# Linear-attention phase: norm sums of K moved to another PSUM bank, and the projections, gate and value scaling reordered across TensorE, ScalarE and VectorE

A Trainium2 kernel in raw Bass, reviewed for correctness before it was run.

## The reference

~~~python
import numpy as np
import jax
import jax.numpy as jnp
def _softmax(x, axis=-1):
    return jax.nn.softmax(x, axis=axis)
def _gelu(x):
    return jax.nn.gelu(x, approximate=True)
def _silu(x):
    return jax.nn.silu(x)
def _sigmoid(x):
    return jax.nn.sigmoid(x)
def _layernorm(x, axis=-1, eps=1e-05):
    m = jnp.mean(x, axis=axis, keepdims=True)
    v = jnp.var(x, axis=axis, keepdims=True)
    return (x - m) / jnp.sqrt(v + eps)
def _scatter_add(tgt, idx, src, axis=0):
    return tgt.at[idx].add(src)
def _segment_sum(src, seg, n):
    return jax.ops.segment_sum(src, seg, n)
kernel_name = 'mk_perceiver_d1_seqx_r4_ddf743'
def setup_inputs(seed: int=0):
    np.random.seed(seed)
    _w = jnp.asarray
    def _rec_inputs():
        import jax
        import jax.numpy as jnp
        _rk = jax.random.key(seed)
        x = -0.0003929 + 0.9999 * jax.random.normal(jax.random.fold_in(_rk, 1), (8, 64, 512), jnp.float32)
        _lenS = 64 - jax.random.randint(jax.random.fold_in(_rk, 7), (8,), 0, max(1, 64 // 4) + 1, jnp.int32)
        _lenS2 = 256 - jax.random.randint(jax.random.fold_in(_rk, 8), (8,), 0, max(1, 256 // 4) + 1, jnp.int32)
        _ctx_1024P = jax.random.normal(jax.random.fold_in(_rk, 11), (8, 16, 256), jnp.float32)
        _ctx_1024c = jax.random.dirichlet(jax.random.fold_in(_rk, 511), 0.3 * jnp.ones((16,), jnp.float32), (8, 256))
        _ctx_1024t = jnp.einsum('bsk,bkd->bsd', _ctx_1024c, _ctx_1024P)
        _ctx_1024t = _ctx_1024t * jax.lax.rsqrt(jnp.mean(jnp.square(_ctx_1024t)) + 1e-12) * 0.953939
        ctx_1024 = 0.000227908 + 0.99994 * (_ctx_1024t + 0.3 * jax.random.normal(jax.random.fold_in(_rk, 611), (8, 256, 256), jnp.float32))
        return (x, ctx_1024)
    x, ctx_1024 = _rec_inputs()
    def _L0_xattn_setup():
        import jax, jax.numpy as jnp
        import numpy as np
        EPS = 1e-05
        def rmsnorm(x, g, eps=EPS):
            var = jnp.mean(jnp.square(x), axis=-1, keepdims=True)
            return x * jax.lax.rsqrt(var + eps) * g
        key = jax.random.key(seed)
        ks = jax.random.split(key, 8)
        B, Sq, Skv = (2, 1024, 128)
        dim, cdim, H, D = (512, 256, 16, 128)
        inner = H * D
        s = lambda f: 1.0 / np.sqrt(f)
        return {'hidden_states': jax.random.normal(ks[0], (B, Sq, dim), jnp.float32), 'encoder_hidden_states': jax.random.normal(ks[1], (B, Skv, cdim), jnp.float32), 'Wq': jax.random.normal(ks[2], (dim, inner), jnp.float32) * s(dim), 'Wk': jax.random.normal(ks[3], (cdim, inner), jnp.float32) * s(cdim), 'Wv': jax.random.normal(ks[4], (cdim, inner), jnp.float32) * s(cdim), 'Wo': jax.random.normal(ks[5], (inner, dim), jnp.float32) * s(inner), 'gq': jnp.ones((D,), jnp.float32), 'gk': jnp.ones((D,), jnp.float32)}
    _L0_xattn_all = _L0_xattn_setup()
    _L0_xattn_in = {k: v for k, v in _L0_xattn_all.items() if k in ('Wq', 'Wk', 'Wv', 'Wo', 'gq', 'gk')}
    del _L0_xattn_all
    def _L0_attn_setup():
        import jax, jax.numpy as jnp
        import numpy as np
        NH = 16
        D = 128
        C = 64
        EPS = 1e-12
        def _l2norm(x):
            n = jnp.linalg.norm(x, axis=-1, keepdims=True)
            return x / jnp.maximum(n, EPS)
        key = jax.random.key(seed)
        ks = jax.random.split(key, 12)
        B, L, H = (4, 1024, 512)
        std = 0.02
        f32 = jnp.float32
        inp = {'hidden_states': jax.random.normal(ks[0], (B, L, H), f32), 'q_w': jax.random.normal(ks[1], (NH * D, H), f32) * std, 'q_b': jnp.zeros((NH * D,), f32), 'k_w': jax.random.normal(ks[2], (NH * D, H), f32) * std, 'k_b': jnp.zeros((NH * D,), f32), 'v_w': jax.random.normal(ks[3], (NH * D, H), f32) * std, 'v_b': jnp.zeros((NH * D,), f32), 'a_w': jax.random.normal(ks[4], (NH, H), f32) * std, 'a_b': jnp.zeros((NH,), f32), 'b_w': jax.random.normal(ks[5], (NH, H), f32) * std, 'b_b': jnp.zeros((NH,), f32), 'og_w': jax.random.normal(ks[6], (NH * D, H), f32) * std, 'o_w': jax.random.normal(ks[7], (H, NH * D), f32) * std, 'o_b': jnp.zeros((H,), f32)}
        return inp
    _L0_attn_all = _L0_attn_setup()
    _L0_attn_in = {k: v for k, v in _L0_attn_all.items() if k in ('q_w', 'q_b', 'k_w', 'k_b', 'v_w', 'v_b', 'a_w', 'a_b', 'b_w', 'b_b', 'og_w', 'o_w', 'o_b')}
    del _L0_attn_all
    def _L0_ffn_setup():
        import jax, jax.numpy as jnp
        import numpy as np
        from jax import lax
        DIM = 512
        INTER = 352
        N_EXPERTS = 32
        TOP_K = 6
        N_SHARED = 2
        CAPACITY = 512
        ROUTE_SCALE = 1.0
        def _gate(xf, gate_w):
            logits = xf @ gate_w.T
            scores = jax.nn.softmax(logits.astype(jnp.float32), axis=-1)
            top_w, top_i = lax.top_k(scores, TOP_K)
            return ((top_w * ROUTE_SCALE).astype(xf.dtype), top_i)
        def _moe(xf, gate_w, w1, w2, w3):
            T, D = xf.shape
            E, CAP = (N_EXPERTS, CAPACITY)
            top_w, top_i = _gate(xf, gate_w)
            e_flat = top_i.reshape(-1)
            t_flat = jnp.repeat(jnp.arange(T), TOP_K)
            w_flat = top_w.reshape(-1)
            order = jnp.argsort(e_flat)
            e_s, t_s, w_s = (e_flat[order], t_flat[order], w_flat[order])
            counts = jnp.zeros((E,), jnp.int32).at[e_s].add(1)
            starts = jnp.concatenate([jnp.zeros((1,), jnp.int32), jnp.cumsum(counts)[:-1]])
            pos = jnp.arange(T * TOP_K, dtype=jnp.int32) - starts[e_s]
            valid = pos < CAP
            buf_idx = jnp.where(valid, e_s * CAP + pos, E * CAP)
            xbuf = jnp.zeros((E * CAP + 1, D), xf.dtype).at[buf_idx].set(xf[t_s])
            xb = xbuf[:E * CAP].reshape(E, CAP, D)
            h = jax.nn.silu(jnp.einsum('ecd,edi->eci', xb, w1)) * jnp.einsum('ecd,edi->eci', xb, w3)
            ob = jnp.einsum('eci,eid->ecd', h, w2).reshape(E * CAP, D)
            ob = jnp.concatenate([ob, jnp.zeros((1, D), ob.dtype)], axis=0)
            y_pairs = ob[buf_idx] * w_s[:, None]
            y = jnp.zeros((T, D), xf.dtype).at[t_s].add(y_pairs)
            return y
        key = jax.random.key(seed)
        ks = jax.random.split(key, 9)
        B, S = (4, 512)
        si = INTER * N_SHARED
        inputs = {'x': jax.random.normal(ks[0], (B, S, DIM), jnp.float32), 'gate_w': jax.random.normal(ks[1], (N_EXPERTS, DIM), jnp.float32), 'w1': jax.random.normal(ks[2], (N_EXPERTS, DIM, INTER), jnp.float32) * DIM ** (-0.5), 'w2': jax.random.normal(ks[3], (N_EXPERTS, INTER, DIM), jnp.float32) * INTER ** (-0.5), 'w3': jax.random.normal(ks[4], (N_EXPERTS, DIM, INTER), jnp.float32) * DIM ** (-0.5), 'sw1': jax.random.normal(ks[5], (DIM, si), jnp.float32) * DIM ** (-0.5), 'sw2': jax.random.normal(ks[6], (si, DIM), jnp.float32) * si ** (-0.5), 'sw3': jax.random.normal(ks[7], (DIM, si), jnp.float32) * DIM ** (-0.5)}
        return inputs
    _L0_ffn_all = _L0_ffn_setup()
    _L0_ffn_in = {k: v for k, v in _L0_ffn_all.items() if k in ('gate_w', 'w1', 'w2', 'w3', 'sw1', 'sw2', 'sw3')}
    del _L0_ffn_all
    return {'x': x, 'ctx_1024': ctx_1024, 'L0_xattn_Wq': _L0_xattn_in['Wq'], 'L0_xattn_Wk': _L0_xattn_in['Wk'], 'L0_xattn_Wv': _L0_xattn_in['Wv'], 'L0_xattn_Wo': _L0_xattn_in['Wo'], 'L0_xattn_gq': _L0_xattn_in['gq'], 'L0_xattn_gk': _L0_xattn_in['gk'], 'L0_attn_q_w': _L0_attn_in['q_w'], 'L0_attn_q_b': _L0_attn_in['q_b'], 'L0_attn_k_w': _L0_attn_in['k_w'], 'L0_attn_k_b': _L0_attn_in['k_b'], 'L0_attn_v_w': _L0_attn_in['v_w'], 'L0_attn_v_b': _L0_attn_in['v_b'], 'L0_attn_a_w': _L0_attn_in['a_w'], 'L0_attn_a_b': _L0_attn_in['a_b'], 'L0_attn_b_w': _L0_attn_in['b_w'], 'L0_attn_b_b': _L0_attn_in['b_b'], 'L0_attn_og_w': _L0_attn_in['og_w'], 'L0_attn_o_w': _L0_attn_in['o_w'], 'L0_attn_o_b': _L0_attn_in['o_b'], 'L0_ffn_gate_w': _L0_ffn_in['gate_w'], 'L0_ffn_w1': _L0_ffn_in['w1'], 'L0_ffn_w2': _L0_ffn_in['w2'], 'L0_ffn_w3': _L0_ffn_in['w3'], 'L0_ffn_sw1': _L0_ffn_in['sw1'], 'L0_ffn_sw2': _L0_ffn_in['sw2'], 'L0_ffn_sw3': _L0_ffn_in['sw3']}
def reference(x, ctx_1024, L0_xattn_Wq, L0_xattn_Wk, L0_xattn_Wv, L0_xattn_Wo, L0_xattn_gq, L0_xattn_gk, L0_attn_q_w, L0_attn_q_b, L0_attn_k_w, L0_attn_k_b, L0_attn_v_w, L0_attn_v_b, L0_attn_a_w, L0_attn_a_b, L0_attn_b_w, L0_attn_b_b, L0_attn_og_w, L0_attn_o_w, L0_attn_o_b, L0_ffn_gate_w, L0_ffn_w1, L0_ffn_w2, L0_ffn_w3, L0_ffn_sw1, L0_ffn_sw2, L0_ffn_sw3):
    import jax
    import jax.numpy as jnp
    def _L0_xattn_ref(hidden_states, encoder_hidden_states, Wq, Wk, Wv, Wo, gq, gk):
        import jax, jax.numpy as jnp
        import numpy as np
        EPS = 1e-05
        def rmsnorm(x, g, eps=EPS):
            var = jnp.mean(jnp.square(x), axis=-1, keepdims=True)
            return x * jax.lax.rsqrt(var + eps) * g
        B, Sq, _ = hidden_states.shape
        Skv = encoder_hidden_states.shape[1]
        D = gq.shape[0]
        H = Wq.shape[1] // D
        scale = 1.0 / np.sqrt(D)
        q = (hidden_states @ Wq).reshape(B, Sq, H, D)
        k = (encoder_hidden_states @ Wk).reshape(B, Skv, H, D)
        v = (encoder_hidden_states @ Wv).reshape(B, Skv, H, D)
        q = rmsnorm(q, gq)
        k = rmsnorm(k, gk)
        scores = jnp.einsum('bqhd,bkhd->bhqk', q, k) * scale
        attn = jax.nn.softmax(scores, axis=-1)
        out = jnp.einsum('bhqk,bkhd->bqhd', attn, v)
        out = out.reshape(B, Sq, H * D)
        return out @ Wo
    def _L0_attn_ref(hidden_states, q_w, q_b, k_w, k_b, v_w, v_b, a_w, a_b, b_w, b_b, og_w, o_w, o_b):
        import jax, jax.numpy as jnp
        import numpy as np
        NH = 16
        D = 128
        C = 64
        EPS = 1e-12
        def _l2norm(x):
            n = jnp.linalg.norm(x, axis=-1, keepdims=True)
            return x / jnp.maximum(n, EPS)
        B, L, H = hidden_states.shape
        nh, d, c = (NH, D, C)
        hs = hidden_states
        q = (hs @ q_w.T + q_b).reshape(B, L, nh, d)
        k = (hs @ k_w.T + k_b).reshape(B, L, nh, d)
        v = (hs @ v_w.T + v_b).reshape(B, L, nh, d)
        beta = jax.nn.softplus(hs @ b_w.T + b_b)
        scale = float(d) ** 0.5
        qn = _l2norm(q / scale)
        kn = _l2norm(k / scale)
        gv = beta[..., None] * v
        nchunks = L // c
        def to_chunks(x):
            return x.reshape(B, nchunks, c, nh, d).transpose(0, 1, 3, 2, 4)
        qc, kc, gvc = (to_chunks(qn), to_chunks(kn), to_chunks(gv))
        attn = jnp.einsum('bnhid,bnhjd->bnhij', qc, kc)
        pos = jnp.arange(c, dtype=jnp.float32)
        dist = jnp.clip(pos[None, :] - pos[:, None], 0.0, None)
        decay = jnp.exp(-0.1 * dist)
        causal = pos[None, :] <= pos[:, None]
        mask = jnp.where(causal, decay, 0.0)
        out = jnp.einsum('bnhij,bnhjd->bnhid', attn * mask, gvc)
        out = out.transpose(0, 1, 3, 2, 4).reshape(B, L, nh * d)
        gate = jax.nn.silu(hs @ og_w.T)
        out = out * gate
        return out @ o_w.T + o_b
    def _L0_ffn_ref(x, gate_w, w1, w2, w3, sw1, sw2, sw3):
        import jax, jax.numpy as jnp
        import numpy as np
        from jax import lax
        DIM = 512
        INTER = 352
        N_EXPERTS = 32
        TOP_K = 6
        N_SHARED = 2
        CAPACITY = 512
        ROUTE_SCALE = 1.0
        def _gate(xf, gate_w):
            logits = xf @ gate_w.T
            scores = jax.nn.softmax(logits.astype(jnp.float32), axis=-1)
            top_w, top_i = lax.top_k(scores, TOP_K)
            return ((top_w * ROUTE_SCALE).astype(xf.dtype), top_i)
        def _moe(xf, gate_w, w1, w2, w3):
            T, D = xf.shape
            E, CAP = (N_EXPERTS, CAPACITY)
            top_w, top_i = _gate(xf, gate_w)
            e_flat = top_i.reshape(-1)
            t_flat = jnp.repeat(jnp.arange(T), TOP_K)
            w_flat = top_w.reshape(-1)
            order = jnp.argsort(e_flat)
            e_s, t_s, w_s = (e_flat[order], t_flat[order], w_flat[order])
            counts = jnp.zeros((E,), jnp.int32).at[e_s].add(1)
            starts = jnp.concatenate([jnp.zeros((1,), jnp.int32), jnp.cumsum(counts)[:-1]])
            pos = jnp.arange(T * TOP_K, dtype=jnp.int32) - starts[e_s]
            valid = pos < CAP
            buf_idx = jnp.where(valid, e_s * CAP + pos, E * CAP)
            xbuf = jnp.zeros((E * CAP + 1, D), xf.dtype).at[buf_idx].set(xf[t_s])
            xb = xbuf[:E * CAP].reshape(E, CAP, D)
            h = jax.nn.silu(jnp.einsum('ecd,edi->eci', xb, w1)) * jnp.einsum('ecd,edi->eci', xb, w3)
            ob = jnp.einsum('eci,eid->ecd', h, w2).reshape(E * CAP, D)
            ob = jnp.concatenate([ob, jnp.zeros((1, D), ob.dtype)], axis=0)
            y_pairs = ob[buf_idx] * w_s[:, None]
            y = jnp.zeros((T, D), xf.dtype).at[t_s].add(y_pairs)
            return y
        shape = x.shape
        xf = x.reshape(-1, DIM)
        y = _moe(xf, gate_w, w1, w2, w3)
        shared = jax.nn.silu(xf @ sw1) * (xf @ sw3) @ sw2
        return (y + shared).reshape(shape)
    x = x + _L0_xattn_ref(_layernorm(x, axis=-1), ctx_1024, L0_xattn_Wq, L0_xattn_Wk, L0_xattn_Wv, L0_xattn_Wo, L0_xattn_gq, L0_xattn_gk)
    x = x + _L0_attn_ref(_layernorm(x, axis=-1), L0_attn_q_w, L0_attn_q_b, L0_attn_k_w, L0_attn_k_b, L0_attn_v_w, L0_attn_v_b, L0_attn_a_w, L0_attn_a_b, L0_attn_b_w, L0_attn_b_b, L0_attn_og_w, L0_attn_o_w, L0_attn_o_b)
    x = x + _L0_ffn_ref(_layernorm(x, axis=-1), L0_ffn_gate_w, L0_ffn_w1, L0_ffn_w2, L0_ffn_w3, L0_ffn_sw1, L0_ffn_sw2, L0_ffn_sw3)
    return x
_drawn_inputs = setup_inputs
def setup_inputs(seed=0):
    import zlib
    import numpy as np
    out = dict(_drawn_inputs(seed))
    spreads = {'L0_xattn_gq': (1.0, 0.2),
     'L0_xattn_gk': (1.0, 0.2),
     'L0_attn_q_b': (0.0, 0.356),
     'L0_attn_k_b': (0.0, 0.1),
     'L0_attn_v_b': (0.0, 0.1),
     'L0_attn_a_b': (0.0, 0.1),
     'L0_attn_b_b': (0.0, 0.8),
     'L0_attn_o_b': (0.0, 0.1)}
    factors = {}
    for name, (base, spread) in spreads.items():
        noise = np.random.default_rng([zlib.crc32(name.encode()), seed]).standard_normal(out[name].shape)
        drawn = base * np.exp(spread * noise) if base else spread * noise
        out[name] = jnp.asarray(drawn.astype(out[name].dtype))
    for name, factor in factors.items():
        out[name] = (out[name] * factor).astype(out[name].dtype)
    return out
~~~

## The kernel before

This version passed the check below.

Parts that the change does not touch are left out, as marked.

~~~python
from contextlib import ExitStack
import concourse.bass as bass
from concourse import mybir
ALU = mybir.AluOpType
ACT = mybir.ActivationFunctionType
AX = mybir.AxisListType
F32 = mybir.dt.float32
F32R = mybir.dt.float32r
I32 = mybir.dt.int32
P = 128
LN_EPS = 1e-5
RMS_EPS = 1e-5
L2_EPS = 1e-12
TOP_K = 6
def perceiver_block(nc, x_in, ctx_in, ctxT_in, Wq, Wk, WkT, Wv, Wo, gq, gk,
                    qwT, q_b, kwT, k_b, vwT, v_b, bwT, b_b, ogwT, owT, o_b,
                    gwT, w1, w2, w3, out):
    T, D = x_in.shape
    NKV, C = ctx_in.shape
    INNER = Wq.shape[1]
    H = INNER // P
    B = 8
    SQ = T // B
    SKV = NKV // B
    TT, DC, CC, KT = T // P, D // P, C // P, NKV // P
    KPB = SKV // P
    HP = H // 2
    JB = 4
    G4 = 512
    RSD = float(P) ** -0.5
    stack = ExitStack()
    with stack:
        def sem(name):
            return stack.enter_context(nc.semaphore(name))
        def sbuf(where, name, shape, dt=F32):
            return where.enter_context(nc.sbuf_tensor(name, shape, dt))
        ps = stack.enter_context(nc.psum_tensor("ps", [P, 8, 512], F32))
# ... lines 38 to 134 left out
        E = gwT.shape[1]
        FF = w1.shape[2]
        FC = -(-FF // P)
        FW = [min(P, FF - c * P) for c in range(FC)]
        CAP = T
        CT = CAP // P
        MI = E + T * TOP_K // P
        ML = MI + 5
# ... lines 143 to 195 left out
        EXPERT, LOADED, FIRST, HELD = range(4)
# ... lines 197 to 203 left out
        SEATS = TT * TOP_K * P
# ... lines 205 to 210 left out
        xn_dram = nc.dram_tensor("xn_scratch", [T + P, D], F32)
        y_dram = [nc.dram_tensor(f"y_scratch{k}", [T + P, D], F32) for k in range(2)]
        rk_dram = nc.dram_tensor("rk_scratch", [H, NKV], F32)
# ... lines 214 to 224 left out
        PS_RKT, PS_BETAT, PS_BETA, PS_LOGITST, PS_LOGITS, PS_POS, PS_PREFIX, PS_LIST, PS_TOKENS = 2, 3, 4, 5, 6, 7, 8, 9, 10
        AC_BETA, AC_LOGITS = 1, 2
        DV_SSK, DV_RK, DV_KQB, DV_VALID, DV_ORDER, DV_LISTS, DV_SEATS, DV_TOKENS = 2, 3, 4, 5, 6, 7, 8, 9
        SP_BETA, SP_ROUTER = 1, 2
        IO_RK, IO_SPARE, IO_TOKENS, IO_X = 32, 80, 96, 112
# ... lines 230 to 280 left out
        LN_STATS_AT = 5
# ... lines 282 to 287 left out
        def ln_tiles_inverse(e, first, last, std):
            e.wait_ge(ln_std_ready, std)
            e.reciprocal(ln_rstd[:, first:last], ln_std[:, first:last]).then_inc(dve_step, 1)
            steps[0] += 1
            e.wait_ge(dve_step, steps[0])
        def ln_tile_scale(e, t, xn):
            e.tensor_scalar(xn[:, t, :], x[:, t, :], ln_mv[:, t, 0:1], ln_rstd[:, t:t + 1],
                            ALU.subtract, ALU.mult).then_inc(xn_ready, 1)
        LN_BANK = ((0, 1, 2, 3), (2, 3, 0, 1), (7, 6, 5, 4))
        def ln_tile_pe(e, n, t, xn, chunk=lambda c: slice(c * P, (c + 1) * P)):
# ... lines 298 to 308 left out
        def ln_act_std(e, n, first, last):
            e.wait_ge(ln_var_ready, TT * n + last)
            e.activation(ln_std[:, first:last], ln_mv[:, first:last, 1], ACT.Sqrt, bias=eps[:, 0:1]).then_inc(ln_std_ready, 1)
        def ln_tile_hi(e, n, t):
            e.wait_ge(xT_ps, TT * n + t + 1)
# ... lines 314 to 321 left out
        AO = H + 2
        YB = (2, 3, 6, 7)
        YL = (2, 3, 0, 1)
        SB = (4, 5, 0, 1)
# ... lines 326 to 390 left out
        def wo_act_head(e, i, k):
# ... lines 392 to 394 left out
            e.activation(wo_h[:, k, :], wo_raw[:, k, :], ACT.Copy).then_inc(wo_hi_s, 1)
            e.activation(ao_h[:, k:k + 1, :], aoT[:, bass.ds(i * 2 + k, 1), :], ACT.Copy).then_inc(ao_hi_s, 1)
        def wo_dve_head(e, i, k):
            e.wait_ge(wo_hi_s, i * 2 + (H + k + 1))
# ... lines 399 to 486 left out
        def xa_dve_scores(e, i, j):
# ... lines 488 to 493 left out
            e.tensor_tensor(sc[:, bb, :], ps[:, SB[j], :].rearrange("p (b n) -> p b n", b=2), rkB[:, bb, :],
                            ALU.mult).then_inc(s_ready, 1)
            e.wait_ge(s_ready, i * 4 + (j + 1))
            e.tensor_reduce(nmx[:, 0, bb], sc[:, bb, :], AX.X, ALU.max, negate=True).then_inc(soft_step, 1)
            e.wait_ge(soft_step, i * SOFT + MAX_AT[j])
            e.tensor_tensor(nmx[:, 1, bb], nmx[:, 0, bb], rq[:, bb], ALU.mult).then_inc(nmx_ready, 1)
        def xa_dve_norm(e, i, j):
            bb = slice(2 * j, 2 * j + 2)
            e.wait_ge(p_ready, i * 4 + (j + 1))
            e.reciprocal(rsm[:, bb], sm[:, bb]).then_inc(soft_step, 1)
            e.wait_ge(soft_step, i * SOFT + SUM_AT[j])
            e.tensor_tensor(sc[:, bb, :], sc[:, bb, :], rsm[:, bb].unsqueeze(2).to_broadcast([P, 2, SKV]),
                            ALU.mult).then_inc(pn_ready, 1)
        def xa_act_rms(e, p):
            e.wait_ge(ss_ps, p + 1)
            e.activation(rms[:, :].rearrange("p (a b) -> p a b", a=2),
                         ps[:, 2:4, :].rearrange("p a (b n) -> p a b n", n=P)[:, :, :, 0], ACT.Sqrt, bias=eps[:, 0:1]).then_inc(rms_ready, 1)
        def xa_dve_rq(e, p):
            e.wait_ge(rms_ready, p + 1)
            e.reciprocal(rq[:, :], rms[:, :]).then_inc(soft_step, 1)
        def xa_dve_qsplit(e, p, k):
            e.wait_ge(qn_hi_s, p * 2 + (k + 1))
            e.scalar_tensor_tensor(qn_l[:, k, :], ps[:, k, :], gqk[:, 2:3], qn_h[:, k, :], ALU.mult, ALU.subtract)\
                .then_inc(qn_split, 1)
        def xa_dve_qp(e, p):
# ... lines 519 to 536 left out
        def xa_pe_ss(e, p, added=None):
# ... lines 538 to 540 left out
            for b in range(B):
                m = e.matmul(ps[:, 2 + b // 4, b % 4 * P:(b % 4 + 1) * P], sq[:, b, :, :].rearrange("p k q -> p (k q)"),
                             ones[:, :], start=True, stop=True)
            m.then_inc(ss_ps, 1)
        def xa_pe_qp(e, p):
# ... lines 546 to 562 left out
        def xa_pe_pT(e, i, j, added=None):
# ... lines 564 to 568 left out
            for n, b in enumerate((2 * j, 2 * j + 1)):
                for t in range(KPB):
                    at = (n * KPB + t) * P
                    m = e.transpose(ps[:, 6 + j % 2, at:at + P], sc[:, b, t * P:(t + 1) * P], ident[:, :])
            m.then_inc(pT_ps, 1)
        def xa_pe_u(e, i, j):
# ... lines 575 to 579 left out
            for c in range(CC):
                for n, b in enumerate((2 * j, 2 * j + 1)):
                    at = (c * 2 + n) * P
                    for t in range(KPB):
                        m = e.matmul(ps[:, 4 + j % 2, at:at + P], ctx[:, b * KPB + t, hcol(c)], pT[:, b, t, :],
                                     start=t == 0, stop=t == KPB - 1)
            m.then_inc(u_ps, 1)
        def xa_pe_ao(e, i):
            e.wait_ge(wv_ready, i + 1)
            e.wait_ge(u_ready, i * 4 + 4)
            for k in range(2):
                for c in range(CC):
                    m = mm3(ps[:, 6 + k, :], wv_h[:, c, hcol(k)], wv_l[:, c, hcol(k)],
                            u_h[:, c, :, k, :], u_l[:, c, :, k, :], c == 0, c == CC - 1)
                m.then_inc(ao_ps, 1)
        def xa_pe_ao_half(n, k):
            bb = slice(n * B // 2, (n + 1) * B // 2)
            for c in range(CC):
                m = mm3(ps[:, 6 + k, ao_half(n)], wv_h[:, c, hcol(k)], wv_l[:, c, hcol(k)],
                        u_h[:, c, bb, k, :], u_l[:, c, bb, k, :], c == 0, c == CC - 1)
            return m
        K_, Q_, V_, G_ = range(4)
        def la_act_split(e, n, p):
            e.wait_ge(lw_in[n], p * 16 + 16)
            e.activation(lw_h[n][:, :, :], lw_raw[n][:, :, :], ACT.Copy).then_inc(lw_hi_s[n], 1)
        def la_pool_split(e, n, p):
            e.wait_ge(lw_hi_s[n], p + 1)
            e.tensor_tensor(lw_l[n][:, :, :], lw_raw[n][:, :, :], lw_h[n][:, :, :], ALU.subtract).then_inc(lw_ready[n], 1)
        def la_proj(e, n, k, bank):
            for c in range(DC):
                m = mm3(ps[:, bank, :], lw_h[n][:, c, hcol(k)], lw_l[n][:, c, hcol(k)], xT_hi[:, c, :], xT_lo[:, c, :],
                        c == 0, c == DC - 1)
            return m
        def la_pe_v(e, i, t):
            tk = slice(t * P, (t + 1) * P)
            for c in range(DC):
                m = mm3(ps[:, 4 + t // 2, (t % 2) * 2 * P:(t % 2 + 1) * 2 * P], xT_hi[:, c, tk], xT_lo[:, c, tk],
                        lw_h[V_][:, c, :], lw_l[V_][:, c, :], c == 0, c == DC - 1)
            if t % 2:
                m.then_inc(v_ps, 1)
        def la_pe_q_sum(e, i, k):
            e.wait_ge(q_sq_split, i * 2 + (k + 1))
            e.matmul(ps[:, 2 + k, :], ones_r[:, :], q_sqh[:, k, :], start=True, stop=False)
            e.matmul(ps[:, 2 + k, :], ones_r[:, :], q_sql[:, k, :], start=False, stop=True).then_inc(q_ss_ps, 1)
        def la_pe_k_sum(e):
            for n in range(2):
                for s in range(TT):
                    m = e.matmul(ps[:, n, s * P:s * P + 1], kq_sq[:, n, s * P:(s + 1) * P], ones[:, 0:1],
                                 start=True, stop=True)
            m.then_inc(k_ss_ps, 1)
        def la_pe_at(e, i):
            e.wait_ge(k_norm, i + 1)
            for k in range(2):
                for t in range(TT):
                    for n in range(2):
                        ch = slice(t * P + n * SQ, t * P + (n + 1) * SQ)
                        m = e.matmul(ps[n * SQ:(n + 1) * SQ, k, ch], kq[:, k, ch], kq[:, 2 + k, ch],
                                     start=True, stop=True)
                m.then_inc(at_ps, 1)
        def la_pe_o(e, i):
            e.wait_ge(v_ready, i * 2 + 2)
            for k in range(2):
                e.wait_ge(at_ready, i * 2 + (k + 1))
                for t in range(TT):
                    tk = slice(t * P, (t + 1) * P)
                    m = e.matmul(ps[:, 4 + k, tk], vt[:, t, hcol(k)], at[:, k, tk], start=True, stop=True)
                m.then_inc(o_ps, 1)
            e.wait_ge(sg_ready, i * 2 + 2)
        def la_pe_first(e):
            ln_tile_pe(e, 1, 1, xn_b)
            e.wait_ge(lw_ready[V_], 1)
            e.wait_ge(ao_ready, H)
            e.wait_ge(xT_ready, TT + 1)
            la_pe_v(e, 0, 0)
            ln_tile_pe(e, 1, 2, xn_b)
            e.wait_ge(xT_ready, TT + 2)
            la_pe_v(e, 0, 1)
            ln_tile_pe(e, 1, 3, xn_b)
            e.wait_ge(xT_ready, TT + 3)
            la_pe_v(e, 0, 2)
            e.wait_ge(small_lo, SP_BETA)
            e.wait_ge(xT_ready, 2 * TT)
            for c in range(DC):
                m = mm3(ps[0:H, 6, :], bw_h[:, c, :], bw_l[:, c, :], xT_hi[:, c, :], xT_lo[:, c, :], c == 0, c == DC - 1)
            m.then_inc(small_ps, 1)
            e.wait_ge(lw_ready[K_], 1)
            la_proj(e, K_, 0, 0).then_inc(kq_ps, 1)
            e.wait_ge(small_act, AC_BETA)
            for t in range(TT):
                m = e.transpose(ps[:, 7, t * H:(t + 1) * H], betaT[:, t * P:(t + 1) * P], ident[0:H, 0:H])
            m.then_inc(small_ps, 1)
            la_proj(e, K_, 1, 1).then_inc(kq_ps, 1)
            e.wait_ge(lw_ready[Q_], 1)
            for k in range(2):
                la_proj(e, Q_, k, 2 + k).then_inc(kq_ps, 1)
            la_pe_q_sum(e, 0, 0)
            la_pe_v(e, 0, 3)
            la_pe_q_sum(e, 0, 1)
            la_pe_k_sum(e)
            e.wait_ge(lw_ready[G_], 1)
            e.wait_ge(sp_dve, 1)
            la_proj(e, G_, 0, 6).then_inc(og_ps, 1)
            la_pe_at(e, 0)
            la_proj(e, G_, 1, 7).then_inc(og_ps, 1)
            la_pe_o(e, 0)
        def la_pe(e, i):
            for n in (K_, Q_):
                e.wait_ge(lw_ready[n], i + 1)
                for k in range(2):
                    la_proj(e, n, k, 2 * n + k).then_inc(kq_ps, 1)
            la_pe_q_sum(e, i, 0)
            e.wait_ge(lw_ready[V_], i + 1)
            e.wait_ge(ao_ready, i * 2 + H)
            for t in range(TT):
                la_pe_v(e, i, t)
                if t == 1:
                    la_pe_q_sum(e, i, 1)
                    la_pe_k_sum(e)
            la_pe_at(e, i)
            e.wait_ge(lw_ready[G_], i + 1)
            la_proj(e, G_, 0, 6).then_inc(og_ps, 1)
            la_proj(e, G_, 1, 7).then_inc(og_ps, 1)
            la_pe_o(e, i)
        def la_act(e, i, more):
            for n in range(4):
                e.wait_ge(kq_ps, i * 4 + (n + 1))
                bias = kq_b[:, n // 2, bass.ds(i * 2 + n % 2, 1)]
                e.activation(kq_sq[:, n, :], ps[:, n, :], ACT.Square, bias=bias, scale=RSD)
                e.activation(kq[:, n, :], ps[:, n, :], ACT.Identity, bias=bias, scale=RSD).then_inc(kq_sq_ready, 1)
            e.wait_ge(ao_ready, i * 2 + H)
            for k in range(2):
                e.wait_ge(q_ss_ps, i * 2 + (k + 1))
                e.activation(q_r[:, k, :], ps[:, 2 + k, :], ACT.Sqrt).then_inc(q_norm, 1)
                if more and k == 0:
                    la_act_split(e, K_, i + 1)
            e.wait_ge(k_ss_ps, i + 1)
            e.activation(k_std[:, :, :], ps[:, 0:2, :].rearrange("p n (t s) -> p n t s", s=P)[:, :, :, 0], ACT.Sqrt).then_inc(k_norm, 1)
            if more:
                la_act_split(e, Q_, i + 1)
                e.wait_ge(v_ps, i * 2 + 2)
                la_act_split(e, V_, i + 1)
            for k in range(2):
                e.wait_ge(og_ps, i * 2 + (k + 1))
                e.activation(sg[:, k, :], ps[:, 6 + k, :], ACT.Silu).then_inc(sg_ready, 1)
            if more:
                la_act_split(e, G_, i + 1)
        def la_dve(e, i):
            def q_split(k):
                e.wait_ge(kq_sq_ready, i * 4 + (k + 3))
                e.tensor_copy(q_sqh[:, k, :], kq_sq[:, 2 + k, :]).then_inc(q_sqh_ready, 1)
                e.wait_ge(q_sqh_ready, i * 2 + (k + 1))
                e.tensor_tensor(q_sql[:, k, :], kq_sq[:, 2 + k, :], q_sqh[:, k, :], ALU.subtract).then_inc(q_sq_split, 1)
            def q_inverse(k):
                e.wait_ge(q_norm, i * 2 + (k + 1))
                e.reciprocal(q_r[:, k, :], q_r[:, k, :]).then_inc(q_recip, 1)
            def q_gate(k):
                e.wait_ge(q_recip, i * 2 + (k + 1))
                e.wait_ge(sg_ready, i * 2 + (k + 1))
                e.scalar_tensor_tensor(sg[:, k, :], q_r[:, k, :], 1.0 / L2_EPS, sg[:, k, :], ALU.min, ALU.mult)\
                    .then_inc(q_gated, 1)
            q_split(0)
            q_split(1)
            q_inverse(0)
            for g in range(2):
                e.wait_ge(v_ps, i * 2 + (g + 1))
                e.tensor_tensor(vt[:, 2 * g:2 * g + 2, :], ps[:, 4 + g, :].rearrange("p (t n) -> p t n", t=2),
                                v_bias[:, bass.ds(i * 2 * P, 2 * P)].unsqueeze(1).to_broadcast([P, 2, 2 * P]),
                                ALU.add).then_inc(v_biased, 1)
                if g == 0:
                    e.wait_ge(k_norm, i + 1)
                    e.tensor_scalar(k_std[:, :, :], k_std[:, :, :], L2_EPS, None, ALU.max).then_inc(k_scaled, 1)
                    e.wait_ge(k_scaled, i * 3 + 1)
                    e.reciprocal(k_r[:, :, :], k_std[:, :, :]).then_inc(k_scaled, 1)
                    e.wait_ge(k_scaled, i * 3 + 2)
                    e.tensor_tensor(v_scale[:, :, :], k_r[:, :, :],
                                    beta[:, :, bass.ds(i * 2, 2)].rearrange("p t h -> p h t"), ALU.mult).then_inc(k_scaled, 1)
                    e.wait_ge(k_scaled, i * 3 + 3)
                e.wait_ge(v_biased, i * 2 + (g + 1))
                for t in (2 * g, 2 * g + 1):
                    v = vt[:, t, :].rearrange("p (h n) -> p h n", h=2)
                    m = e.tensor_tensor(v, v, v_scale[:, :, t].unsqueeze(2).to_broadcast([P, 2, P]), ALU.mult)
                m.then_inc(v_ready, 1)
            for k in range(2):
                e.wait_ge(at_ps, i * 2 + (k + 1))
                e.tensor_tensor(at[:, k, :].rearrange("p (t n) -> p t n", t=TT),
                                ps[:, k, :].rearrange("p (t n) -> p t n", t=TT),
                                mask[:, :].unsqueeze(1).to_broadcast([P, TT, P]), ALU.mult).then_inc(at_ready, 1)
            q_inverse(1)
            for k in range(2):
                q_gate(k)
            for k in range(2):
                e.wait_ge(o_ps, i * 2 + (k + 1))
                e.wait_ge(q_gated, i * 2 + (k + 1))
                e.tensor_tensor(aoT[:, bass.ds(i * 2 + k, 1), :], ps[:, 4 + k:5 + k, :], sg[:, k:k + 1, :],
                                ALU.mult).then_inc(ao_ready, 1)
        NSH = 2 * TT
        def strided(c):
            return slice(c, D, DC)
        every = slice(None)
        LC = 3 * P
        def fcs(c):
            return slice((FC - 1) * P, FF) if c == FC - 1 else slice(c, (FC - 1) * P, FC - 1)
        def item_value(e, row, m, most=1):
            return e.value_load(lst[0:1, row, bass.ds(m, 1)], min_val=0, max_val=most)
        def slot(w):
            return w if isinstance(w, int) else bass.ds(w, 1)
        def ex_up_half(n, lh, ll, k, w, ready):
            nc.tensor.wait_ge(w13_ready, ready + (n - 1))
            for c in range(DC):
                m = mm3(ps[:, 2 * n + k, 0:FF], lh(c), ll(c), w13_h[:, slot(w), n, c, :], w13_l[:, slot(w), n, c, :],
                        c == 0, c == DC - 1)
            m.then_inc((h1_ps, h3_ps)[n], 1)
        def ex_up(lh, ll, k, w, ready):
            for n in range(2):
                ex_up_half(n, lh, ll, k, w, ready)
        def ex_hT(e, k, u, read=None):
            e.wait_ge(h_ready, u + 1)
            e.wait_ge(hT_ready, u if read is None else read)
            for c in range(FC):
                m = e.transpose(ps[0:FW[c], 5, c * P:(c + 1) * P], h[:, k, fcs(c)], ident[:, :])
            m.then_inc(hT_ps, 1)
        def ex_down(e, k, u, w, landed, bank_free=None):
            e.wait_ge(hT_ready, u + 1)
            if bank_free is not None:
                e.wait_ge(d_read, bank_free)
            e.wait_ge(landed[0], landed[1])
            for c in range(FC):
                r = slice(0, FW[c])
                m = e.matmul(ps[:, 6 + k, :], hT[r, k, c, :], w2_raw[r, slot(w), c, :], start=c == 0, stop=c == FC - 1)
            m.then_inc(d_ps, 1)
        def ex_down_halves(e, m, k, w):
            e.wait_ge(hT_ready, m * 2 + (NSH + 2))
# ... lines 812 to 826 left out
        def ex_act_silu(e, k, u):
            e.wait_ge(h1_ps, u + 1)
            e.activation(h1[:, k, :], ps[:, k, 0:FF], ACT.Silu).then_inc(h1_ready, 1)
        def ex_dve_h(e, k, u):
            e.wait_ge(h1_ready, u + 1)
            e.wait_ge(h3_ps, u + 1)
            e.tensor_tensor(h[:, k, :], h1[:, k, :], ps[:, 2 + k, 0:FF], ALU.mult).then_inc(h_ready, 1)
        def ex_act_hT(e, k, u):
            e.wait_ge(hT_ps, u + 1)
# ... lines 836 to 854 left out
        def ex_act_ob(e, i, k, out=ob):
# ... lines 856 to 858 left out
            e.wait_ge(d_ps, m + (NSH + 1))
            e.activation(out[:, k, :], ps[:, 6 + k, :], ACT.Copy, scale=wl[:, bass.ds(m, 1)]).then_inc(d_read, 1)
        def ex_act_xT(e, m, k):
            e.wait_ge(xeT_ps, m + 1)
# ... lines 863 to 905 left out
        def ex_dve_give(e, i, k):
            m = i * 2 + k
            if not isinstance(i, int) or i > 0:
                e.wait_ge(acc_done[k], i * 16)
            e.tensor_copy(give[:, k:k + 1], tl[:, bass.ds(m, 1)]).then_inc(give_ready, 1)
        def ex_dve_x(e, u):
            e.wait_ge(d_ps, u + 1)
# ... lines 913 to 915 left out
        def homes(e, i):
            e.wait_ge(pool_consts, 10)
            for k in range(2):
                e.tensor_scalar(home[:, k, :], iota_t[:, :], tl_f[:, 1, bass.ds(i * 2 + k, 1)], None,
                                ALU.is_equal).then_inc(home_ready, 1)
        def ex_dve_ob_low(e, i, k):
            m = i * 2 + k
            e.wait_ge(d_read, m + (NSH + 1))
            e.scalar_tensor_tensor(ob_l[:, k, :], ps[:, 6 + k, :], wl[:, bass.ds(m, 1)], ob_h[:, k, :], ALU.mult,
                                   ALU.subtract).then_inc(home_ready, 1)
        def ex_dve(e, i, k, own, ahead=None, last=False):
# ... lines 927 to 947 left out
        def ex_dve_take(e, m, k):
            e.tensor_copy(take[:, k:k + 1], tl[:, bass.ds(m, 1)]).then_inc(take_ready, 1)
        def ex_gather(e, k):
            e.indirect_dma_start(xe[:, k, :], None, xn_dram.ap(), bass.IndirectOffsetOnAxis(ap=take[:, k:k + 1], axis=0),
                                 bounds_check=T - 1, oob_is_err=False).then_inc(xe_in[k], 16)
        def ex_scatter(e, k):
            e.indirect_dma_start(y_dram[k].ap(), bass.IndirectOffsetOnAxis(ap=give[:, k:k + 1], axis=0), ob[:, k, :], None,
                                 bounds_check=T - 1, oob_is_err=False, compute_op=ALU.add).then_inc(acc_done[k], 16)
        def ex_pool_scatter(e, i, k):
# ... lines 957 to 1012 left out
        SOFT = 1 + 2 * JB
        MAX_AT, SUM_AT = (2, 3, 5, 7), (4, 6, 8, 9)
# ... lines 1015 to 1018 left out
        def _(e):
# ... lines 1020 to 1043 left out
            def pair_weights(p):
                e.wait_ge(wq_ready, p)
                e.dma_start(wq_raw[:, :, :], wq_r[bass.ds(p, 1)].rearrange("h p c n -> p (h c) n")).then_inc(wq_in, 16)
                e.wait_ge(wkT_ready, p)
                e.dma_start(wkT_raw[:, :, :], wkT_r[bass.ds(p, 1)].rearrange("h p k c -> p (h k) c")).then_inc(wkT_in, 16)
            pair_weights(1)
            e.wait_ge(rkT_ready, 2)
# ... lines 1051 to 1054 left out
            for k in range(2):
                e.dma_start(rkB[k * SQ:(k + 1) * SQ, :, :].rearrange("p b n -> p (b n)"),
                            rk_dram.ap()[k:k + 1, :].to_broadcast([SQ, NKV])).then_inc(rkB_first, 16)
            def pair_rest(p):
                e.wait_ge(wv_ready, p)
                e.dma_start(wv_raw[:, :, :], wv_r[bass.ds(p, 1)].rearrange("h p c n -> p (h c) n")).then_inc(wv_in, 16)
                for j in range(JB):
                    e.wait_ge(s_ready, p * 4 + (j - 3))
                    for k in range(2):
                        src = rk_r[bass.ds(p, 1), k, j, :]
                        e.dma_start(rkB[k * SQ:(k + 1) * SQ, 2 * j:2 * j + 2, :].rearrange("p b n -> p (b n)"),
                                    src.to_broadcast([SQ, 2 * SKV])).then_inc(rkB_in[j], 16)
            wo_r = Wo.rearrange("(h k p) n -> h k p n", k=2, p=P)
            for k in range(2):
                e.dma_start(wo_raw[:, k, :], wo_r[0, k]).then_inc(wo_in[k], 16)
            def pair_out(p):
                for k in range(2):
                    e.wait_ge(wo_ready, p * 2 + (k - 1))
                    e.dma_start(wo_raw[:, k:k + 1, :], wo_r[bass.ds(p, 1), k].rearrange("h p n -> p h n")).then_inc(wo_in[k], 16)
            pair_rest(1)
            pair_weights(2)
            pair_out(1)
            e.dma_start(xn_dram.ap()[T:T + P, :], zeros[:, :]).then_inc(scratch_io, 16)
            for k in range(2):
                e.dma_start(y_dram[k].ap().rearrange("(t p) d -> p t d", p=P),
                            zeros[:, :].unsqueeze(1).to_broadcast([P, TT + 1, D])).then_inc(scratch_io, 16)
            with e.Fori(2, HP - 1) as p:
                pair_rest(p)
# ... lines 1083 to 1086 left out
            for n in range(3):
                e.dma_start(lw_raw[n][:, :, :], lw_r[n][0]).then_inc(lw_in[n], 16)
            e.dma_start(bb_B[:, :], b_b.rearrange("(a n) -> a n", a=1).to_broadcast([P, H])).then_inc(lin_in, 16)
            e.dma_start(bw_raw[:, :, :], bwT.rearrange("(c p) h -> p c h", p=P)).then_inc(lin_in, 16)
            e.dma_start(kq_b[:, 0, :], k_b.rearrange("(h p) -> p h", p=P), allow_slow_non_contiguous=True).then_inc(lin_in, 16)
            e.dma_start(kq_b[:, 1, :], q_b.rearrange("(h p) -> p h", p=P), allow_slow_non_contiguous=True).then_inc(lin_in, 16)
            e.wait_ge(ao_ready, H)
            e.dma_start(lw_raw[3][:, :, :], lw_r[3][0]).then_inc(lw_in[3], 16)
            e.dma_start(ob_B[:, :], o_b.rearrange("(a n) -> a n", a=1).to_broadcast([P, D])).then_inc(lin_late, 16)
            e.dma_start(v_bias[:, :], v_b.rearrange("(a n) -> a n", a=1).to_broadcast([P, INNER])).then_inc(lin_late, 16)
            with e.Fori(1, HP) as p:
                for n in range(4):
                    e.wait_ge(lw_ready[n], p)
                    e.dma_start(lw_raw[n][:, :, :], lw_r[n][bass.ds(p, 1)].rearrange("h p c n -> p (h c) n"))\
                        .then_inc(lw_in[n], 16)
# ... lines 1102 to 1150 left out
        def _(e):
            e.memset(ident[:, :], 0.0).then_inc(consts, 1)
            e.memset(ones[:, :], 1.0).then_inc(consts, 1)
            e.memset(zeros[:, :], 0.0).then_inc(consts, 1)
            e.memset(eps[:, :], LN_EPS).then_inc(consts, 1)
# ... lines 1156 to 1169 left out
            e.wait_ge(ao_ready, H)
            e.memset(mask[:, :], 1.0).then_inc(consts, 1)
            e.wait_ge(consts, 6)
            e.affine_select(out=mask[:, :], in_=mask[:, :], compare_op=ALU.is_ge, fill=0.0, base=0,
                            pattern=[[1, P]], channel_multiplier=-1).then_inc(consts, 1)
            e.wait_ge(consts, 7)
            e.affine_select(out=mask[:, SQ:P], in_=mask[:, SQ:P], compare_op=ALU.is_ge, fill=0.0, base=-SQ,
                            pattern=[[0, P - SQ]], channel_multiplier=1).then_inc(mask_ready, 1)
            e.wait_ge(small_hi, SP_BETA)
            e.tensor_tensor(bw_l[:, :, :], bw_raw[:, :, :], bw_h[:, :, :], ALU.subtract).then_inc(small_lo, 1)
# ... lines 1180 to 1217 left out
        def _(e):
# ... lines 1219 to 1253 left out
            e.wait_ge(small_dve, DV_SSK)
            e.activation(rk_rms[:, :, :], ssk[:, :, :], ACT.Sqrt, bias=eps[:, 0:1]).then_inc(rk_sqrt, 1)
            xa_act_q(e, 0, 0)
            e.wait_ge(small_ps, PS_RKT)
# ... lines 1258 to 1261 left out
            xa_act_qp(e, 0)
            def pair(i, more):
                if more:
                    xa_act_weights(e, i + 1)
# ... lines 1266 to 1376 left out
        def _(e):
# ... lines 1378 to 1405 left out
            e.wait_ge(g_in_s, 32)
            e.tensor_tensor(gqk[:, 2:3], gqk[:, 0:1], gqk[:, 1:2], ALU.mult).then_inc(small_dve, 1)
            with e.Fori(1, 3) as g:
                for t in range(KT):
# ... lines 1410 to 1416 left out
            e.wait_ge(rk_sqrt, 1)
            e.reciprocal(ssk[:, :, :], rk_rms[:, :, :]).then_inc(dve_step, 1)
            steps[0] += 1
            e.wait_ge(dve_step, steps[0])
            e.tensor_scalar(ssk[:, :, :], ssk[:, :, :], RSD, None, ALU.mult).then_inc(small_dve, 1)
            for k in range(2):
                xa_dve_qsplit(e, 0, k)
            xa_dve_rq(e, 0)
            xa_dve_qp(e, 0)
            def pair(i, more, y=None):
                e.wait_ge(soft_step, i * SOFT + 1)
                xa_dve_scores(e, i, 0)
# ... lines 1429 to 1495 left out
            e.wait_ge(lin_in, 64)
            e.tensor_scalar(kq_b[:, :, :], kq_b[:, :, :], RSD, None, ALU.mult).then_inc(small_dve, 1)
            e.wait_ge(lin_late, 32)
            for t in range(TT):
# ... lines 1500 to 1504 left out
            step(e.tensor_tensor(sp[:, 0, :].rearrange("p (t h) -> p t h", h=H), ps[:, 7, 0:TT * H].rearrange("p (t h) -> p t h", h=H),
                                 bb_B[:, :].unsqueeze(1).to_broadcast([P, TT, H]), ALU.add))
            e.scalar_tensor_tensor(sp[:, 1, :], sp[:, 0, :], -1.0, sp[:, 0, :], ALU.mult, ALU.min).then_inc(sp_dve, 1)
            e.wait_ge(sp_act, 1)
            e.tensor_scalar(sp[:, 2, :], sp[:, 1, :], 1.0, None, ALU.add).then_inc(sp_dve, 1)
# ... lines 1510 to 1541 left out
            def router():
                lg = ps[:, 4, 0:TT * E].rearrange("p (t n) -> p t n", n=E)
                e.wait_ge(small_ps, PS_LOGITS)
                e.tensor_reduce(r_small[:, 0, :], lg, AX.X, ALU.max, negate=True).then_inc(rt_dve, 1)
                e.wait_ge(rt_act, 1)
                step(e.reciprocal(r_small[:, 2, :], r_small[:, 1, :]))
                step(e.tensor_tensor(gate[:, :, :], gate[:, :, :], r_small[:, 2, :].unsqueeze(2).to_broadcast([P, TT, E]), ALU.mult))
                for t in range(TT):
                    e.max(top_w[:, t, :], gate[:, t, :]).then_inc(dve_step, 1)
                steps[0] += TT
                e.wait_ge(dve_step, steps[0])
# ... lines 1553 to 1556 left out
            def choices():
                step(e.tensor_copy(top_f[:, :, :], top_i[:, :, :]))
                e.wait_ge(pool_consts, 9)
                for t in range(TT):
                    e.tensor_tensor(hot[:, t, :, :], iota_e[:, 0:E].unsqueeze(1).to_broadcast([P, TOP_K, E]),
                                    top_f[:, t, 0:TOP_K].unsqueeze(2).to_broadcast([P, TOP_K, E]), ALU.is_equal).then_inc(dve_step, 1)
                steps[0] += TT
                e.wait_ge(dve_step, steps[0])
# ... lines 1565 to 1569 left out
                for t in range(TT):
                    step(e.tensor_tensor(before[:, t + 1, :], before[:, t, :], chosen[:, t, :], ALU.add))
                e.tensor_copy(chosen4[:, :, :], before[:, TT, :].unsqueeze(2).to_broadcast([P, E, CT])).then_inc(rt_dve, 1)
            def counts():
                e.wait_ge(small_ps, PS_POS)
# ... lines 1575 to 1580 left out
                step(e.tensor_tensor(cnt[:, 1:2], cnt[:, 0:1], part[:, 1:2], ALU.is_gt))
                e.tensor_scalar(valid_B[:, :], ones[:, :], cnt[:, 1:2], None, ALU.mult).then_inc(small_dve, 1)
            def places():
                e.wait_ge(small_ps, PS_PREFIX)
                step(e.tensor_copy(cnt[:, 2:4], ps[:, 4, 2 * P + 1:2 * P + 3]))
                step(e.tensor_copy(start[:, :], ps[:, 4, 2 * P + 3:2 * P + 3 + E]))
                e.tensor_scalar(m_hot[:, :], iota_e[:, 0:ML], cnt[:, 2:3], cnt[:, 1:2], ALU.is_equal, ALU.mult).then_inc(small_dve, 1)
                step(e.scalar_tensor_tensor(pos[:, :, :], start[:, :].unsqueeze(1).to_broadcast([P, TT, E]), float(P),
                                            pos[:, :, :], ALU.mult, ALU.add))
                for t in range(TT):
                    e.tensor_tensor(hotp[:, t, :, :], hot[:, t, :, :], pos[:, t, :].unsqueeze(1).to_broadcast([P, TOP_K, E]),
                                    ALU.mult).then_inc(dve_step, 1)
                steps[0] += TT
                e.wait_ge(dve_step, steps[0])
# ... lines 1595 to 1616 left out
            def seats():
                for t in range(TT):
                    q = slice(t * TOP_K, (t + 1) * TOP_K)
                    e.tensor_tensor(seat[:, q, :], iota_e[:, :].unsqueeze(1).to_broadcast([P, TOP_K, P]),
                                    slot_rm[:, 0, q].unsqueeze(2).to_broadcast([P, TOP_K, P]), ALU.is_equal).then_inc(dve_step, 1)
                steps[0] += TT
            def items():
                for t in range(TT):
                    q = slice(t * TOP_K, (t + 1) * TOP_K)
                    e.tensor_tensor(item[:, q, 0, :], iota_e[:, 0:ML].unsqueeze(1).to_broadcast([P, TOP_K, ML]),
                                    slot_rm[:, 1, q].unsqueeze(2).to_broadcast([P, TOP_K, ML]), ALU.is_equal).then_inc(dve_step, 1)
                steps[0] += TT
                e.wait_ge(dve_step, steps[0])
                for t in range(TT):
                    q = slice(t * TOP_K, (t + 1) * TOP_K)
                    e.tensor_tensor(item[:, q, 1, :], item[:, q, 0, :],
                                    top_w[:, t, 0:TOP_K].unsqueeze(2).to_broadcast([P, TOP_K, ML]), ALU.mult).then_inc(dve_step, 1)
                steps[0] += TT
                e.wait_ge(dve_step, steps[0])
                for t in range(TT):
                    q = slice(t * TOP_K, (t + 1) * TOP_K)
                    e.tensor_scalar(item[:, q, 0, :], item[:, q, 0, :], tok_1[:, t:t + 1], None, ALU.mult).then_inc(dve_step, 1)
                steps[0] += TT
                e.wait_ge(dve_step, steps[0])
# ... lines 1641 to 1689 left out
        def _(e):
# ... lines 1691 to 1726 left out
            e.wait_ge(ctx_in_s, 16)
            def pair(i, more, y=None):
                for j in range(JB):
                    xa_pe_scores(e, i, j)
# ... lines 1731 to 1874 left out
def kernel(x, ctx_1024, L0_xattn_Wq, L0_xattn_Wk, L0_xattn_Wv, L0_xattn_Wo, L0_xattn_gq, L0_xattn_gk,
# ... lines 1876 to 1903 left out
    for name, a in host.items():
        a = np.ascontiguousarray(a)
        arrays[f"in_{name}"] = a
        args[name] = nc.dram_tensor(f"in_{name}", a.shape, mybir.dt.from_np(a.dtype), kind="ExternalInput").ap()
    out = nc.dram_tensor("out_0", tokens.shape, mybir.dt.from_np(tokens.dtype), kind="ExternalOutput").ap()
# ... lines 1909 to 1912 left out
~~~

## The change

The change takes the K-norm round trip off the path to the attention scores. The column sums of K² go to eight columns of bank 6 instead of banks 0 and 1, so the score matmuls can start once K and Q are in SBUF, without waiting for ScalarE's square root. The gate projections swap banks (head 0 in bank 7, head 1 in bank 6), so only the second waits for the norm to be read. VectorE masks the scores first and scales V by beta/|k| afterwards.

~~~diff
--- before.py
+++ after.py
@@ -623,13 +623,13 @@
             e.matmul(ps[:, 2 + k, :], ones_r[:, :], q_sql[:, k, :], start=False, stop=True).then_inc(q_ss_ps, 1)
         def la_pe_k_sum(e):
             for n in range(2):
                 for s in range(TT):
-                    m = e.matmul(ps[:, n, s * P:s * P + 1], kq_sq[:, n, s * P:(s + 1) * P], ones[:, 0:1],
-                                 start=True, stop=True)
+                    for c in range(2):
+                        m = e.matmul(ps[c * SQ:(c + 1) * SQ, 6, n * TT + s:n * TT + s + 1],
+                                     kq_sq[:, n, s * P + c * SQ:s * P + (c + 1) * SQ], ones[:, 0:1], start=True, stop=True)
             m.then_inc(k_ss_ps, 1)
         def la_pe_at(e, i):
-            e.wait_ge(k_norm, i + 1)
             for k in range(2):
                 for t in range(TT):
                     for n in range(2):
                         ch = slice(t * P + n * SQ, t * P + (n + 1) * SQ)
@@ -644,8 +644,13 @@
                     tk = slice(t * P, (t + 1) * P)
                     m = e.matmul(ps[:, 4 + k, tk], vt[:, t, hcol(k)], at[:, k, tk], start=True, stop=True)
                 m.then_inc(o_ps, 1)
             e.wait_ge(sg_ready, i * 2 + 2)
+        def la_pe_gate(e, i):
+            e.wait_ge(lw_ready[G_], i + 1)
+            la_proj(e, G_, 0, 7).then_inc(og_ps, 1)
+            e.wait_ge(k_norm, i + 1)
+            la_proj(e, G_, 1, 6).then_inc(og_ps, 1)
         def la_pe_first(e):
             ln_tile_pe(e, 1, 1, xn_b)
             e.wait_ge(lw_ready[V_], 1)
             e.wait_ge(ao_ready, H)
@@ -674,14 +679,12 @@
                 la_proj(e, Q_, k, 2 + k).then_inc(kq_ps, 1)
             la_pe_q_sum(e, 0, 0)
             la_pe_v(e, 0, 3)
             la_pe_q_sum(e, 0, 1)
+            la_pe_at(e, 0)
             la_pe_k_sum(e)
-            e.wait_ge(lw_ready[G_], 1)
             e.wait_ge(sp_dve, 1)
-            la_proj(e, G_, 0, 6).then_inc(og_ps, 1)
-            la_pe_at(e, 0)
-            la_proj(e, G_, 1, 7).then_inc(og_ps, 1)
+            la_pe_gate(e, 0)
             la_pe_o(e, 0)
         def la_pe(e, i):
             for n in (K_, Q_):
                 e.wait_ge(lw_ready[n], i + 1)
@@ -693,13 +696,11 @@
             for t in range(TT):
                 la_pe_v(e, i, t)
                 if t == 1:
                     la_pe_q_sum(e, i, 1)
-                    la_pe_k_sum(e)
             la_pe_at(e, i)
-            e.wait_ge(lw_ready[G_], i + 1)
-            la_proj(e, G_, 0, 6).then_inc(og_ps, 1)
-            la_proj(e, G_, 1, 7).then_inc(og_ps, 1)
+            la_pe_k_sum(e)
+            la_pe_gate(e, i)
             la_pe_o(e, i)
         def la_act(e, i, more):
             for n in range(4):
                 e.wait_ge(kq_ps, i * 4 + (n + 1))
@@ -711,17 +712,17 @@
                 e.wait_ge(q_ss_ps, i * 2 + (k + 1))
                 e.activation(q_r[:, k, :], ps[:, 2 + k, :], ACT.Sqrt).then_inc(q_norm, 1)
                 if more and k == 0:
                     la_act_split(e, K_, i + 1)
-            e.wait_ge(k_ss_ps, i + 1)
-            e.activation(k_std[:, :, :], ps[:, 0:2, :].rearrange("p n (t s) -> p n t s", s=P)[:, :, :, 0], ACT.Sqrt).then_inc(k_norm, 1)
             if more:
                 la_act_split(e, Q_, i + 1)
-                e.wait_ge(v_ps, i * 2 + 2)
+            e.wait_ge(k_ss_ps, i + 1)
+            e.activation(k_std[:, :, :], ps[:, 6, 0:2 * TT].rearrange("p (n t) -> p n t", n=2), ACT.Sqrt).then_inc(k_norm, 1)
+            if more:
                 la_act_split(e, V_, i + 1)
             for k in range(2):
                 e.wait_ge(og_ps, i * 2 + (k + 1))
-                e.activation(sg[:, k, :], ps[:, 6 + k, :], ACT.Silu).then_inc(sg_ready, 1)
+                e.activation(sg[:, k, :], ps[:, 7 - k, :], ACT.Silu).then_inc(sg_ready, 1)
             if more:
                 la_act_split(e, G_, i + 1)
         def la_dve(e, i):
             def q_split(k):
@@ -744,27 +745,27 @@
                 e.wait_ge(v_ps, i * 2 + (g + 1))
                 e.tensor_tensor(vt[:, 2 * g:2 * g + 2, :], ps[:, 4 + g, :].rearrange("p (t n) -> p t n", t=2),
                                 v_bias[:, bass.ds(i * 2 * P, 2 * P)].unsqueeze(1).to_broadcast([P, 2, 2 * P]),
                                 ALU.add).then_inc(v_biased, 1)
-                if g == 0:
-                    e.wait_ge(k_norm, i + 1)
-                    e.tensor_scalar(k_std[:, :, :], k_std[:, :, :], L2_EPS, None, ALU.max).then_inc(k_scaled, 1)
-                    e.wait_ge(k_scaled, i * 3 + 1)
-                    e.reciprocal(k_r[:, :, :], k_std[:, :, :]).then_inc(k_scaled, 1)
-                    e.wait_ge(k_scaled, i * 3 + 2)
-                    e.tensor_tensor(v_scale[:, :, :], k_r[:, :, :],
-                                    beta[:, :, bass.ds(i * 2, 2)].rearrange("p t h -> p h t"), ALU.mult).then_inc(k_scaled, 1)
-                    e.wait_ge(k_scaled, i * 3 + 3)
+            for k in range(2):
+                e.wait_ge(at_ps, i * 2 + (k + 1))
+                e.tensor_tensor(at[:, k, :].rearrange("p (t n) -> p t n", t=TT),
+                                ps[:, k, :].rearrange("p (t n) -> p t n", t=TT),
+                                mask[:, :].unsqueeze(1).to_broadcast([P, TT, P]), ALU.mult).then_inc(at_ready, 1)
+            e.wait_ge(k_norm, i + 1)
+            e.tensor_scalar(k_std[:, :, :], k_std[:, :, :], L2_EPS, None, ALU.max).then_inc(k_scaled, 1)
+            e.wait_ge(k_scaled, i * 3 + 1)
+            e.reciprocal(k_r[:, :, :], k_std[:, :, :]).then_inc(k_scaled, 1)
+            e.wait_ge(k_scaled, i * 3 + 2)
+            e.tensor_tensor(v_scale[:, :, :], k_r[:, :, :],
+                            beta[:, :, bass.ds(i * 2, 2)].rearrange("p t h -> p h t"), ALU.mult).then_inc(k_scaled, 1)
+            e.wait_ge(k_scaled, i * 3 + 3)
+            for g in range(2):
                 e.wait_ge(v_biased, i * 2 + (g + 1))
                 for t in (2 * g, 2 * g + 1):
                     v = vt[:, t, :].rearrange("p (h n) -> p h n", h=2)
                     m = e.tensor_tensor(v, v, v_scale[:, :, t].unsqueeze(2).to_broadcast([P, 2, P]), ALU.mult)
                 m.then_inc(v_ready, 1)
-            for k in range(2):
-                e.wait_ge(at_ps, i * 2 + (k + 1))
-                e.tensor_tensor(at[:, k, :].rearrange("p (t n) -> p t n", t=TT),
-                                ps[:, k, :].rearrange("p (t n) -> p t n", t=TT),
-                                mask[:, :].unsqueeze(1).to_broadcast([P, TT, P]), ALU.mult).then_inc(at_ready, 1)
             q_inverse(1)
             for k in range(2):
                 q_gate(k)
             for k in range(2):
~~~

## The check

The check is the build for the chip, then a run in the instruction-level simulator with its race detector on. The run must end, and the outputs must be finite and agree with the reference within bounds. The ways it can end:

A. it passes
B. a data race: two accesses to the same memory (SBUF, PSUM or DRAM) that nothing orders, a PSUM bank conflict among them
C. a semaphore race: a wait that different increments can meet, or an increment or clear that is not ordered with a wait and can change what the wait sees
D. deadlock or hang: instructions wait on each other for ever, whether the build finds the cycle, the simulator stops, or the run times out
E. NaN or inf turns up in an output or on the way
F. wrong values: finite, but they differ from the reference by more than the check allows
G. a read of memory that was never written or still holds another tile's data, or an access out of bounds
H. the build refuses the kernel: no space, an operand or instruction that the hardware rules do not allow, or a check of the builder such as low-precision accumulation
I. the chip stops the program with an error

## The review, before the run

**Scores without the `k_norm` wait (banks 0, 1).** `la_pe_at` now has no wait of its own. It reads `kq[:, 0..3]` and overwrites banks 0 and 1, which ScalarE reads as the K projection. TensorE has just passed `e.wait_ge(q_sq_split, i * 2 + (k + 1))` with k = 1. VectorE raises that count only after `kq_sq_ready >= i*4+4`, which means all four Identity activations are done, so both the reads of banks 0 and 1 and the writes of `kq` are ordered. The K sums no longer use these banks. The next trip's K projection follows `la_pe_o`, which waits for both `at_ready` counts. Safe.

**Bank 6.**
- In trip 0 the beta matmul used it. TensorE waited `small_act >= AC_BETA` before the beta transposes, so ScalarE has read it.
- `la_pe_k_sum` then writes columns 0..7. ScalarE reads them after `k_ss_ps >= i+1`.
- The second gate projection overwrites the bank after `e.wait_ge(k_norm, i + 1)`. Silu k=1 reads `ps[:, 7 - k, :]`, which is bank 6.
- The next trip's sums come after `e.wait_ge(sg_ready, i * 2 + 2)`. Safe.

**Bank 7.** The beta transposes are read by VectorE before `sp_dve` reaches 1, and TensorE waits for that before `la_pe_gate`. In later trips `sg_ready` covers it. Head k lands in bank 7-k and is read from 7-k into `sg[:, k]`, so the heads are not swapped.

**Sum layout.** Tile s, half c uses stationary columns `s*128 + c*64 ...` and output partitions `c*64 ...`, so partition = token within the tile, as before. The column is `n*4+s`, and `"p (n t) -> p n t", n=2` matches. All 128 partitions × 8 columns are written. Every matmul has `start=True, stop=True`. The Trainium skill's PSUM page says start clears only the written bits of the bank and quadrants, not the data, so earlier columns survive. The old code already packed four such columns per bank. Output at partition 64 with M=64 already occurs in `la_pe_at`.

**V weights.** The wait on `v_ps` before `la_act_split(e, V_, i + 1)` is gone. `k_ss_ps >= i+1` now stands in for it. In both `la_pe_first` and `la_pe` every `la_pe_v` precedes `la_pe_k_sum` in TensorE order, so `lw_h[V_]` and, through `lw_hi_s`, `lw_l[V_]` are free. Least trusted place, since it rests on program order alone, but it holds. The Q split needs only `kq_ps >= i*4+4`, already waited.

**VectorE order.** Two adds raise `v_biased` to `i*2+2`. The masks wait `at_ps`. The norm chain raises `k_scaled` three times, each waited for. The multiplies wait `v_biased` and follow `k_scaled >= i*3+3`. `v_ready` still gains two per trip, so TensorE's write of banks 4 and 5 in `la_pe_o` follows VectorE's reads of V. `k_std`, `q_r` and `sg` are protected from the next trip by ScalarE's `ao_ready >= i*2+H`. `beta` is read later than before.

**Deadlock.** Scores need only `q_sq_split`. The sums come next. ScalarE's `k_norm` needs those sums, plus K and Q weight loads whose `lw_ready` waits were met in the current trip. G1 needs `k_norm`. VectorE needs `at_ps`, then `k_norm`, both ahead of anything that waits on it. In trip 0 `sp_dve` is raised before `la_dve(0)`: the old order would itself have hung otherwise, because its scores came after that wait. There is no cycle. With `more` false only the weight splits drop out.

**Numerics.** The products and fp32 sums are the same; only their schedule differs.

What remains is hidden code, such as where VectorE waits for `mask_ready`. `la_dve` never had that wait inside, so it must lie before the call.

Chances: A 91%, B 3%, C 1%, D 1%, E 0.5%, F 1%, G 0.5%, H 1.5%, I 0.5%.

Forecast: A

## The result

The version passed the check. It also gave the right result on a Trainium2 chip.

## Which parts matter

Each of these was run through the same check:

- the change without its part at lines 627 to 631 (from `m = e.matmul(ps[:, n, s * P:s * P + 1], kq_sq[:, n, s * P:(s + 1) * P]`) of the kernel before: deadlocked ("DeadlockException: Deadlock detected! / simulate(): machine quiescent with 50 timeline(s) still parked — deadlock: /   core 0 I-1222: parked on SemWait { wait: SyncWait { sync_type: semaphore, id: 183, ant_name: Some("lw_hi_s2"), wait_mode: sem_ge_reg, wait_value: None, wait_reg: Some("Pool_tmp_1215") }, receive_overhead_ns: 35 }")
- the change without its part at lines 748 to 766 (from `if g == 0:`) of the kernel before: passed the check

## Why

The change moves the K sums behind the score matmuls, so the scores may no longer depend on the square root of those sums. The first run with a part left out tests this.

**The cycle that the change avoids.** That run put lines 627 to 631 back: the old sums in banks 0 and 1, and `e.wait_ge(k_norm, i + 1)` at the head of `la_pe_at`. The rest of the new order stayed. On TensorE the waiter now stands first: `la_pe_at(e, 0)` precedes `la_pe_k_sum(e)`. On ScalarE, `e.wait_ge(k_ss_ps, i + 1)` stands before the Sqrt that raises `k_norm`.

TensorE therefore waits for `k_norm`, and ScalarE waits for a `k_ss_ps` that TensorE raises only later in its own order. The tool found Pool parked on `lw_hi_s2`. Index 2 is `V_`, and ScalarE raises it in `la_act_split(e, V_, i + 1)`, after the wait at which it is stuck. Pool is a bystander in that message. `la_pe` has the same order, so a later trip would hang too if it were reached.

**Scores in banks 0 and 1.** With the `k_norm` wait gone, `la_pe_q_sum`'s `e.wait_ge(q_sq_split, i * 2 + (k + 1))` does the work. VectorE raises that count only after `kq_sq_ready` reaches `i*4+4`, so all four `kq` writes and the reads of the projection banks are done.

**Bank 6.** The eight sum columns are read by the Sqrt that raises `k_norm`. Only then does `e.wait_ge(k_norm, i + 1)` let the second gate projection overwrite the bank. Without that wait it would race with the read (not run). The eight columns survive each other's `start=True` because, by the PSUM page of the Trainium skill, starting clears bits and not data.

**Heads.** Head k of the gate lands in bank 7-k and `ps[:, 7 - k, :]` reads it there. Keeping `6 + k` would have fed each head the other's bank, and the read of bank 6 for k = 0 would not have been ordered with the projection into it (not run).

**V weights.** `e.wait_ge(v_ps, i * 2 + 2)` is gone, and `k_ss_ps` takes its place. This is sound only because every `la_pe_v` now precedes `la_pe_k_sum`. Had the call stayed at `t == 1`, ScalarE could overwrite `lw_h[V_]` while the last two token tiles still read it (not run).

**VectorE order.** The second run restored the norm chain and the V scaling before the masks, and it passed. Nothing that TensorE must do in a trip before `k_norm` waits for that trip's `at_ready`, so neither order hangs, and the check found no fault in the old one. The new one is a matter of scheduling.

The evidence does not separate the two halves of lines 627 to 631. Bringing back only the old sum addresses was not run. By the code it would write into the scores' banks after the scores, and the Sqrt would read bank 6 where no sum was put. Whether the change saves time is not shown.

## On a chip

A simulator pass does not by itself show that the silicon avoids a PSUM collision. The skill's PSUM page says two engines on one bank and quadrant at the same time raise an error and can corrupt data, and that this goes by bank and quadrant, not by address. This version also gave the right result on a Trainium2 chip, which covers that run and no other timing.

## The review in hindsight

The forecast was right. The step that decided it was finding, for each dropped wait, the wait that replaces it: `q_sq_split` for the scores and `k_ss_ps` for the V weights.

"Scores need only `q_sq_split`. The sums come next." is the independence that the hanging run removes by restoring the `k_norm` wait. The review did not spell out that moving the sums behind the scores requires the deletion of that wait, though its deadlock paragraph contains what is needed.

It named the V weights as the least trusted place, "since it rests on program order alone". The passing run found no race there. Its account of the VectorE order is correct; the second run adds that this order was not needed to pass the check. No real flaw appears.

## What to carry to other kernels

When a producer is moved later on an engine, look on that same engine for waits that now stand before it and depend on it through another engine; the run with the `k_norm` wait restored hung in exactly this way. When a wait is deleted, name the surviving wait that covers each buffer, and check that the increment it waits for still comes after the buffer's last reader or writer in the new order. The semaphore named in a deadlock message may belong to a bystander: follow who should raise it, and what that engine waits for first. A part of a reorder whose removal still passes may be a matter of scheduling; the pass shows that this check found no fault without it, and the waits still have to be read to say why.
